# A change to a kernel

A Trainium2 kernel in Tile for eight cores. Each change is traced through the code before it is run; then its result is given, and at the end why.

## The inputs

From the reference program:

~~~python
kernel_name = 'mk_vit_tower_cls_d1_tok_img2048_r4_cd61d4'
~~~

The reference program's inputs, by name, type and shape, before any split over the cores:

~~~text
x: bfloat16 [16, 256, 64, 2]
cls_tok: bfloat16 [1, 1, 512]
L0_tok_log_dt: bfloat16 [256]
L0_tok_B_ri: bfloat16 [256, 64, 2]
L0_tok_inv_A_real: bfloat16 [256, 64]
L0_tok_A_imag: bfloat16 [256, 64]
L0_attn_gamma: bfloat16 [512]
L0_attn_beta: bfloat16 [512]
L0_attn_W_in: bfloat16 [512, 384]
L0_attn_b_in: bfloat16 [384]
L0_attn_W_out: bfloat16 [128, 512]
L0_attn_b_out: bfloat16 [512]
L0_attn_W_skip: bfloat16 [512, 512]
L0_attn_b_skip: bfloat16 [512]
L0_ffn_gate_w: bfloat16 [512, 8]
L0_ffn_w_gate: bfloat16 [8, 512, 352]
L0_ffn_w_up: bfloat16 [8, 512, 352]
L0_ffn_w_down: bfloat16 [8, 352, 512]
L0_ffn_sw_gate: bfloat16 [512, 704]
L0_ffn_sw_up: bfloat16 [512, 704]
L0_ffn_sw_down: bfloat16 [704, 512]
~~~

## The kernel

This version passes the check below. Parts that the changes do not touch are left out, as marked.

~~~python
from concourse import mybir, bass
from concourse.libnrt import PhysicalAddress, get_dma_mask_from_physical, logical_to_physical_core_id
from concourse.masks import make_identity
F32 = mybir.dt.float32
BF16 = mybir.dt.bfloat16
U32 = mybir.dt.uint32
I32 = mybir.dt.int32
ALU = mybir.AluOpType
ACTF = mybir.ActivationFunctionType
AX = mybir.AxisListType
_R = ("core_a", "core_b", "hbm")
def input_shard_spec():
# ... lines 13 to 19 left out
def kernel(tc, ins, outs):
    nc = tc.nc
    V, S, G, T = nc.vector, nc.scalar, nc.gpsimd, nc.tensor
# ... lines 23 to 26 left out
    with es:
        cp = es.enter_context(tc.sbuf_pool(name="const", bufs=1))
        wk = es.enter_context(tc.sbuf_pool(name="work", bufs=2))
        pgu = es.enter_context(tc.psum_pool(name="pgu", bufs=4))
        py_ = es.enter_context(tc.psum_pool(name="py", bufs=2))
        pm = es.enter_context(tc.psum_pool(name="pm", bufs=2))
        ts = contextlib.ExitStack()
        ats = contextlib.ExitStack()
        ap = ats.enter_context(tc.sbuf_pool(name='att', bufs=1, side="right"))
        tp = ts.enter_context(tc.sbuf_pool(name='tok', bufs=1))
        def ps(shape, dt=F32):
            return pm.tile(shape, dt, name="pm", tag="pm")
        def acc(shape, dt=F32):
            return pgu.tile(shape, dt, name="pgu", tag="pgu")
        def psy(shape, dt=F32):
            return py_.tile(shape, dt, name="py", tag="py")
        par = tp.tile([16, 4, 2, 64], BF16, name="par")
        br = tp.tile([16, 2, 64, 2], BF16, name="br")
        ldt = tp.tile([16, 2], BF16, name="ldt")
# ... lines 46 to 50 left out
        xt = tp.tile([128, 4, 128], BF16, name="xt")
        nc.sync.dma_start(out=xt[:], in_=ins["x"].rearrange("c h n r -> (c h) (n r)").rearrange("(i p) f -> p i f", p=128))
        vec = cp.tile([23, 128], BF16, name="vec")
        vrows = [("L0_attn_gamma", 0, 4), ("L0_attn_beta", 4, 8), ("L0_attn_b_in", 8, 11), ("L0_attn_b_out", 15, 19), ("L0_attn_b_skip", 19, 23)]
        for name, r0, r1 in vrows:
            nc.sync.dma_start(out=vec[r0:r1, :], in_=ins[name].rearrange("(k p) -> k p", p=128))
        nc.sync.dma_start(out=vec[11:15, :], in_=ins["cls_tok"].rearrange("a b (k p) -> (a b k) p", p=128))
        b12 = cp.tile([2, 512], BF16, name="b12")
        nc.sync.dma_start(out=b12[0:1], in_=ins["L0_attn_b_out"][:].unsqueeze(0))
        nc.sync.dma_start(out=b12[1:2], in_=ins["L0_attn_b_skip"][:].unsqueeze(0))
        ident = cp.tile([128, 128], BF16, name="ident")
        make_identity(nc, ident[:])
        mhalf = cp.tile([128, 8], F32, name="mhalf")
        G.memset(mhalf[:], -0.5)
        junk = cp.tile([128, 1], F32, name="junk")
        S.activation(junk[:], mhalf[:, 0:1], ACTF.Exp)
        win = ap.tile([128, 4, 384], BF16, name="win")
        nc.sync.dma_start(out=win[:], in_=ins["L0_attn_W_in"].rearrange("(k p) s -> p k s", p=128))
# ... lines 69 to 81 left out
        swd = cp.tile([128, 6, 512], BF16, name="swd")
        def load_expert(e):
            nc.sync.dma_start(out=wg[:, e], in_=ins["L0_ffn_w_gate"][e].rearrange("(k p) s -> p k s", p=128))
            nc.sync.dma_start(out=wu[:, e], in_=ins["L0_ffn_w_up"][e].rearrange("(k p) s -> p k s", p=128))
            nc.sync.dma_start(out=wd[:, e, 0:2], in_=ins["L0_ffn_w_down"][e, 0:256].rearrange("(k p) s -> p k s", p=128))
            nc.sync.dma_start(out=wd[32:128, e, 2], in_=ins["L0_ffn_w_down"][e, 256:352])
        for e in range(6):
            load_expert(e)
        def load_rest(z):
            for e in range(6, 8):
                for w in (wg, wu):
                    G.tensor_copy(w[0:1, e, 0, 0:1], z)
                G.tensor_copy(wd[0:1, e, 0, 0:1], z)
                G.tensor_copy(wd[32:33, e, 2, 0:1], z)
                load_expert(e)
            G.tensor_copy(swd[0:1, 0, 0:1], z)
            G.tensor_copy(swd[64:65, 5, 0:1], z)
            nc.sync.dma_start(out=swd[:, 0:5], in_=ins["L0_ffn_sw_down"][0:640, :].rearrange("(k p) s -> p k s", p=128))
            nc.sync.dma_start(out=swd[64:128, 5], in_=ins["L0_ffn_sw_down"][640:704, :])
        pP = ps([128, 5, 16], BF16)
        for k in range(2):
            T.transpose(pP[:, k], par[:, k].rearrange("g a n -> g (a n)"), ident[0:16, 0:16])
        V.tensor_copy(par[:, 2], br[:, :, :, 0])
        V.tensor_copy(par[:, 3], br[:, :, :, 1])
        ldtb = tp.tile([16, 2, 64], BF16, name="ldtb")
        S.copy(ldtb[:], ldt[:].unsqueeze(2).to_broadcast([16, 2, 64]))
        T.transpose(pP[:, 4], ldtb[:].rearrange("g a n -> g (a n)"), ident[0:16, 0:16])
        for k in range(2, 4):
            T.transpose(pP[:, k], par[:, k].rearrange("g a n -> g (a n)"), ident[0:16, 0:16])
        sm = tp.tile([128, 24, 16], F32, name="sm")
        AR, DT, AI, BR, BI, ZR, ZI, U1, ZI2, U2, DEN, Q, GR, GI, A1, A2, B1, B2, ZQ = range(19)
        f = lambda k: sm[:, k]
        S.activation(f(DT), pP[:, 4], ACTF.Exp)
        S.activation(f(AR), pP[:, 0], ACTF.Exp)
        V.tensor_copy(f(AI), pP[:, 1])
        S.copy(sm[:, BR:BI + 1], pP[:, 2:4])
        S.activation(junk[:], f(AR)[:, 0:1], ACTF.Silu)
        V.scalar_tensor_tensor(f(ZR), f(AR), -0.5, f(DT), ALU.mult, ALU.mult)
        V.scalar_tensor_tensor(f(ZI), f(AI), 0.5, f(DT), ALU.mult, ALU.mult)
        V.tensor_scalar(f(U1), f(ZR), -1.0, 1.0, ALU.mult, ALU.add)
        V.tensor_mul(f(ZI2), f(ZI), f(ZI))
        V.tensor_mul(f(U2), f(U1), f(U1))
        V.tensor_add(f(DEN), f(U2), f(ZI2))
        V.reciprocal(f(DEN), f(DEN))
        V.tensor_mul(f(ZQ), f(ZR), f(ZR))
        V.tensor_add(f(ZQ), f(ZQ), f(ZI2))
        V.tensor_scalar(f(ZQ), f(ZQ), -1.0, 1.0, ALU.mult, ALU.add)
        va = tp.tile([128, 2, 17, 16], F32, name="va")
        G.memset(va[:, 0, 0], 1.0)
        G.memset(va[:, 1, 0], 0.0)
# ... lines 132 to 189 stand in the diff
        hT = ap.tile([128, 4, 16, 32], BF16, name="hT")
        def gen_w(gh):
            gs = slice(8 * gh, 8 * gh + 8)
            cb = ct[:, :, :, gs].rearrange("p a c g -> p (a c) g").unsqueeze(1).to_broadcast([128, 4, 32, 8])
            V.tensor_tensor(w1[gh][:].rearrange("p l a c g -> p l (a c) g"), cb, v0b[:, 0, :, gs].unsqueeze(2).to_broadcast([128, 4, 32, 8]), ALU.mult)
            for a in range(2):
                V.tensor_tensor(w2[gh][:, :, 1 - a], ct[:, a, :, gs].unsqueeze(1).to_broadcast([128, 4, 16, 8]),
                                v0b[:, 2 - a, :, gs].unsqueeze(2).to_broadcast([128, 4, 16, 8]), ALU.mult)
            if gh == 1:
                V.tensor_tensor(w1[gh][:], w1[gh][:], w2[gh][:], ALU.add)
        def gen_v(gh):
            gs = slice(8 * gh, 8 * gh + 8)
            for t, src in enumerate((vab, va2)):
                for pl in range(2):
                    V.tensor_tensor(v1[gh][:, t, pl], src[:, pl, :, gs].unsqueeze(1).to_broadcast([128, 8, 16, 8]),
                                    vbb[:, t, :, gs].unsqueeze(2).to_broadcast([128, 8, 16, 8]), ALU.mult)
        def k_mm(gh):
            ws = (w1, w2) if gh == 0 else (w1,)
            pk = [acc([128, 8, 4, 16]) for _ in range(2)]
            ms = [(t, pl, w) for t in range(2) for pl in range(2) for w in ws]
            for g in range(8):
                for m, (t, pl, w) in enumerate(ms):
                    for a in range(2):
                        pa_ = slice(64 * a, 64 * a + 64)
                        T.matmul(pk[a][:, g], lhsT=v1[gh][pa_, t, pl, :, :, g],
                                 rhs=w[gh][pa_, :, pl, :, g],
                                 start=(m == 0), stop=(m == len(ms) - 1))
            for a in range(2):
# ... lines 218 to 300 stand in the diff
            for j in range(nt):
                V.max(mx[:, j], lg[:, j])
                V.max_index(ix[:, j], mx[:, j], lg[:, j])
            ixf = pool.tile([128, nt, 2], F32, name="ixf" + tag, tag="ixf" + tag)
            V.tensor_copy(ixf[:], ix[:, :, 0:2])
            m12 = pool.tile([128, nt, 2, 8], BF16, name="m12" + tag, tag="m12" + tag)
            V.tensor_tensor(m12[:], iota8[:].unsqueeze(1).unsqueeze(1).to_broadcast([128, nt, 2, 8]), ixf[:].unsqueeze(3).to_broadcast([128, nt, 2, 8]), ALU.is_equal)
            return m12, mx
        def weights(eng, lg, mx, m12, nt, pool, tag, out_):
            dl = pool.tile([128, nt, 9], F32, name="dl" + tag, tag="dl" + tag)
            tt = pool.tile([128, nt, 9], F32, name="tt" + tag, tag="tt" + tag)
            ex = pool.tile([128, nt, 9], F32, name="ex" + tag, tag="ex" + tag)
            sm_ = pool.tile([128, nt], F32, name="sm" + tag, tag="sm" + tag)
            cm = pool.tile([128, nt, 8], F32, name="cm" + tag, tag="cm" + tag)
            eng.tensor_tensor(dl[:, :, 0:8], lg, mx[:, :, 0:1].to_broadcast([128, nt, 8]), ALU.subtract)
            eng.tensor_tensor(dl[:, :, 8], mx[:, :, 1], mx[:, :, 0], ALU.subtract)
            S.activation(tt[:], dl[:], ACTF.Tanh, scale=0.5)
            eng.tensor_scalar(ex[:], tt[:], -1.0, 1.0, ALU.mult, ALU.add)
            V.reciprocal(ex[:], ex[:])
            eng.tensor_scalar(tt[:], tt[:], 1.0, None, ALU.add)
            eng.tensor_tensor(ex[:], tt[:], ex[:], ALU.mult)
            V.tensor_reduce(sm_[:], ex[:, :, 0:8], AX.X, ALU.add)
            V.reciprocal(sm_[:], sm_[:])
            eng.tensor_tensor(cm[:], ex[:, :, 8:9].to_broadcast([128, nt, 8]), m12[:, :, 1], ALU.mult)
            eng.tensor_tensor(cm[:], cm[:], m12[:, :, 0], ALU.add)
# ... lines 326 to 333 stand in the diff
        gx = small([128, 4, 8])
        lgc = small([128, 8])
        hd, hd2, hj, ht, hv = small([128, 4]), small([128, 4]), small([128, 4]), small([128, 2]), small([128, 2])
        def cls_h_mm():
            pyc = acc([128, 4])
            for o in range(4):
                for k in range(4):
                    T.matmul(pyc[:, o:o + 1], lhsT=wskip[:, k, 128 * o:128 * o + 128], rhs=x1c[:, k:k + 1], start=(k == 0), stop=False)
                T.matmul(pyc[:, o:o + 1], lhsT=wout[:, 128 * o:128 * o + 128], rhs=yc[:], start=False, stop=True)
            S.copy(h1c[:], pyc[:])
        def cls_h_add():
            for r0 in (11, 15, 19):
                G.tensor_tensor(h1c[:], h1c[:], vcol[:, r0:r0 + 4], ALU.add)
        def cls_sum(x, q):
            S.activation(hj[:], x, ACTF.Copy, accum_out=ht[:, q:q + 1])
        def cls_sum_mm(q):
            p = acc([128, 1])
            T.matmul(p[:], lhsT=mean[:], rhs=ht[:, q:q + 1], start=True, stop=True)
            S.copy(hv[:, q:q + 1], p[:])
        def cls_center():
            G.tensor_scalar(hd[:], h1c[:], hv[:, 0:1], None, ALU.subtract)
            G.tensor_tensor(hd2[:], hd[:], hd[:], ALU.mult)
        def cls_norm():
            v = hv[:, 1:2]
            G.tensor_scalar(v, v, EPS, None, ALU.add)
            G.tensor_tensor(v, v, mhalf[:, 0:1], ALU.pow)
            G.tensor_scalar(xnc[:], hd[:], v, None, ALU.mult)
# ... lines 361 to 367 stand in the diff
        def cls_route():
            lg1 = lgc[:].unsqueeze(1)
            m12c, mxc = top2(lg1, 1, ap, "c")
            weights(V, lg1, mxc, m12c, 1, ap, "c", cwt[:])
        stri = cp.tile([128, 128], BF16, name="stri")
        G.affine_select(out=stri[:], in_=ones[:], pattern=[[1, 128]], compare_op=ALU.is_gt, fill=0.0, base=0, channel_multiplier=-1)
        iota = cp.tile([128, 128, 8], BF16, name="iota")
        G.iota(iota[:], [[1, 128], [0, 8]], base=0, channel_multiplier=0, allow_small_or_imprecise_dtypes=True)
        eoff = cp.tile([128, 8], F32, name="eoff")
        G.iota(eoff[:], [[128, 8]], base=-1, channel_multiplier=0, allow_small_or_imprecise_dtypes=True)
        tokid = cp.tile([128, 2], F32, name="tokid")
# ... lines 379 to 387 stand in the diff
        pidc = ap.tile([128, 1], F32, name="pidc")
        V.tensor_copy(pidc[:], iota8[:, bass.ds(pid_v, 1)])
        V.memset(wd[0:32, :, 2], 0.0)
        V.memset(swd[0:64, 5], 0.0)
        ts.close()
        mp = es.enter_context(tc.sbuf_pool(name='moe', bufs=1))
        x2T = ap.tile([128, 4, 512], BF16, name="x2T")
        xnT = cp.tile([128, 4, 520], BF16, name="xnT")
        xn = mp.tile([128, 4, 512], BF16, name="xn")
        t1s = cp.tile([128, 4, 512], F32, name="t1s")
        skb = ap.tile([128, 4, 512], BF16, name="skb")
        rs2i = cp.tile([128, 4], F32, name="rs2i")
        cols = lambda i: slice(128 * i, 128 * i + 128)
        ncol = lambda i: slice(128 * i + 8 * (i // 2), 128 * i + 8 * (i // 2) + 128)
        dg = ap.tile([128, 512], F32, name="dg")
        ab = ap.tile([128, 512], F32, name="ab")
        th = ap.tile([128, 512], F32, name="th")
        al = ap.tile([128, 512], F32, name="al")
        ub = ap.tile([128, 512], F32, name="ub")
        hl = ap.tile([128, 2, 256], F32, name="hl")
        pr = ap.tile([128, 2, 256], F32, name="pr")
        yT = ap.tile([128, 512], BF16, name="yT")
        hb1 = ap.tile([128, 1], F32, name="hb1")
        G.tensor_scalar(hb1[:], binc[:, 1:2], 0.5, None, ALU.mult)
        st = [ap.tile([128, 2, 6], F32, name=f"st{a}") for a in range(2)]
        mv = [ap.tile([128, 2, 2], F32, name=f"mv{a}") for a in range(2)]
        q0 = [ap.tile([128, 2], F32, name=f"q0{a}") for a in range(2)]
        q1 = [ap.tile([128, 2], F32, name=f"q1{a}") for a in range(2)]
        r0 = [ap.tile([128, 2], F32, name=f"r0{a}") for a in range(2)]
        r1 = [ap.tile([128, 2], F32, name=f"r1{a}") for a in range(2)]
        nb = [ap.tile([128, 2], F32, name=f"nb{a}") for a in range(2)]
        x2 = [ap.tile([128, 512], BF16, name=f"x2{i}") for i in range(4)]
        ph = [None, None]
        px = [None, None]
        def pre_t(a):
            ph[a] = psy([128, 2, 512], BF16)
            for j in range(2):
                for l in range(4):
                    T.transpose(ph[a][:, j, 128 * l:128 * l + 128], hT[:, l, 8 * a + 4 * j:8 * a + 4 * j + 4].rearrange("p c h -> p (c h)"), ident[:])
        def pre_s(a, js=(0, 1)):
            for j in js:
                V.bn_stats(st[a][:, j], ph[a][:, j])
            if 1 not in js:
                return
            for j in range(2):
                V.bn_aggr(mv[a][:, j], st[a][:, j])
            V.tensor_scalar(q0[a][:], mv[a][:, :, 1], 1.0 + EPS, EPS * EPS, ALU.mult, ALU.add)
            G.tensor_tensor(r0[a][:], q0[a][:], mhalf[:, 0:2], ALU.pow)
        def pre_x(a):
            V.scalar_tensor_tensor(nb[a][:], mv[a][:, :, 0], -1.0, r0[a][:], ALU.mult, ALU.mult)
            S.activation(x2[2 * a][:], ph[a][:, 0], ACTF.Identity, bias=nb[a][:, 0:1], scale=r0[a][:, 0:1])
            V.tensor_scalar(x2[2 * a + 1][:], ph[a][:, 1], mv[a][:, 1, 0:1], r0[a][:, 1:2], ALU.subtract, ALU.mult)
        def pre_xt(a):
            px[a] = [ps([128, 2, 256], BF16) for _ in range(2)]
            for j in (1, 0):
                for l in range(4):
                    T.transpose(px[a][l // 2][:, l % 2, 128 * j:128 * j + 128], x2[2 * a + j][:, 128 * l:128 * l + 128], ident[:])
        def pre_e(a, eng):
            c0 = 256 * a
            if eng is S:
                S.copy(x2T[:, 0:2, c0:c0 + 256], px[a][0][:])
            else:
                V.tensor_copy(x2T[:, 2:4, c0:c0 + 256], px[a][1][:])
        def pre_r(a):
            i0 = 2 * a
            V.tensor_scalar(q1[a][:], mv[a][:, :, 1], EPS, None, ALU.add)
            G.tensor_tensor(r1[a][:], q1[a][:], mhalf[:, 0:2], ALU.pow)
# ... lines 455 to 457 left out
        def gates_mm(a):
            c0, c1 = 256 * a, 256 * a + 256
            pg[a] = [acc([128, 256]) for _ in range(3)]
            for j in (0, 1, 2):
                for k in range(4):
                    T.matmul(pg[a][j][:], lhsT=wing[:, k, 128 * j:128 * j + 128], rhs=x2T[:, k, c0:c1], start=(k == 0), stop=(k == 3))
        def gates_a(a, which):
            c0, c1 = 256 * a, 256 * a + 256
            if 0 in which:
                S.activation(al[:, c0:c1], pg[a][0][:], ACTF.Tanh, bias=hb0[:], scale=0.5)
            if 1 in which:
                S.activation(ub[:, c0:c1], pg[a][1][:], ACTF.Identity, bias=hb1[:], scale=0.5)
            if 2 in which:
                S.activation(th[:, c0:c1], pg[a][2][:], ACTF.Tanh, bias=binc[:, 2:3], scale=1.0)
        def gates_v(cc, a):
            c0, c1 = 256 * a, 256 * a + 256
            dga, aba = dg[:, c0:c1], ab[:, c0:c1]
            V.tensor_scalar(dga, al[:, c0:c1], -0.5, 0.5, ALU.mult, ALU.add)
            V.scalar_tensor_tensor(aba, al[:, c0:c1], 1.0, ub[:, c0:c1], ALU.add, ALU.mult)
# ... lines 477 to 480 left out
            V.tensor_tensor_scan(pr[:, a], dga, pz[:, a], 0.0, ALU.mult, ALU.add)
            V.tensor_tensor_scan(hl[:, a], dga, aba, 0.0, ALU.mult, ALU.add)
            V.tensor_copy(mine[a][:, 0:8], cv(pr)[:, :, 31])
            V.tensor_copy(mine[a][:, 8:16], cv(hl)[:, :, 31])
            inc = cc.remote_dma_broadcast_einops(every[a][:, 1:9], mine[a][:], remote_sem=cc.sems[a], repeat="R p f -> S p R f")
            cc.wait_inc(cc.sems[a], inc, acquire=[every[a][:, 1:9]])
            G.tensor_tensor(al[:, c0:c1], pr[:, a], th[:, c0:c1], ALU.mult)
            G.tensor_tensor(ub[:, c0:c1], hl[:, a], th[:, c0:c1], ALU.mult)
        def skip(i):
# ... lines 490 to 492 left out
            S.activation(skb[:, i], psk[:], ACTF.Copy, scale=rs2i[:, i:i + 1])
        def carry(a):
# ... lines 495 to 497 left out
            V.tensor_copy(cde[:].rearrange("p t c q -> p (t c) q"), every[a][:].rearrange("p q f -> p f q"))
            fc = lambda z: z.rearrange("p c q -> p (c q)")
            V.tensor_tensor_scan(fc(cs[:]), fc(cde[:, 0]), fc(cde[:, 1]), 0.0, ALU.mult, ALU.add)
# ... lines 501 to 503 left out
            V.tensor_tensor(hs.rearrange("p (c h) -> p c h", h=32), al[:, c0:c1].rearrange("p (c h) -> p c h", h=32), cin[:].unsqueeze(2).to_broadcast([128, 8, 32]), ALU.mult)
            V.tensor_tensor(yT[:, c0:c1], hs, ub[:, c0:c1], ALU.add)
# ... lines 506 to 509 left out
        def h1_start(i):
            pA[i] = acc([128, 512])
            T.matmul(pA[i][:], lhsT=ones[0:2, :], rhs=b12[:], start=True, stop=False)
            for l in range(4):
                T.matmul(pA[i][:, 128 * l:128 * l + 128], lhsT=hT[:, l, 4 * i:4 * i + 4].rearrange("p c h -> p (c h)"), rhs=ident[:], start=False, stop=False)
            T.matmul(pA[i][:], lhsT=ident[:], rhs=skb[:, i], start=False, stop=False)
        def fill(n, w=256):
            warm = acc([128, w])
            for _ in range(n):
                T.matmul(warm[:], lhsT=ident[:], rhs=hT[:, 3].rearrange("p c h -> p (c h)")[:, 0:w], start=True, stop=True)
# ... lines 520 to 522 left out
        def h1_s(a):
# ... lines 524 to 529 left out
            V.tensor_scalar(rn[:, i0:i0 + 2], mv2[:, i0:i0 + 2, 1], EPS, None, ALU.add)
            G.tensor_tensor(rn[:, i0:i0 + 2], rn[:, i0:i0 + 2], mhalf[:, 0:2], ALU.pow)
        def h1_x(a):
            i0 = 2 * a
            V.scalar_tensor_tensor(nb2[:, i0:i0 + 2], mv2[:, i0:i0 + 2, 0], -1.0, rn[:, i0:i0 + 2], ALU.mult, ALU.mult)
            S.activation(xn[:, i0], pA[i0][:], ACTF.Identity, bias=nb2[:, i0:i0 + 1], scale=rn[:, i0:i0 + 1])
            V.tensor_scalar(xn[:, i0 + 1], pA[i0 + 1][:], mv2[:, i0 + 1, 0:1], rn[:, i0 + 1:i0 + 2], ALU.subtract, ALU.mult)
            for j in range(2):
                nc.sync.dma_start(out=xd[a][128 * j:128 * j + 128, :], in_=xn[:, i0 + j])
        def h1_t(a):
            i0 = 2 * a
            px[a] = [ps([128, 2, 256], BF16) for _ in range(2)]
            for j in (0, 1):
                for l in range(4):
                    T.transpose(px[a][l // 2][:, l % 2, 128 * j:128 * j + 128], xn[:, i0 + j, 128 * l:128 * l + 128], ident[:])
        def h1_e(a):
            c0 = 264 * a
            S.copy(xnT[:, 0:2, c0:c0 + 256], px[a][0][:])
            V.tensor_copy(xnT[:, 2:4, c0:c0 + 256], px[a][1][:])
        def h1_k(a):
            for i in (2 * a, 2 * a + 1):
                S.copy(t1s[:, i], pA[i][:])
# ... lines 552 to 561 left out
        class Router:
            def __init__(r, a):
                r.a = a
            def logits(r):
                a = r.a
                r.lg = cp.tile([128, 2, 8], F32, name=f"lg{a}")
                pl = ps([128, 2, 8])
# ... lines 569 to 574 left out
                V.tensor_tensor(r.mm[:], r.m12[:, :, 0], r.m12[:, :, 1], ALU.add)
            def ranks(r):
                a, mm = r.a, r.mm
                pp = ps([128, 3, 8])
                T.matmul(pp[:, 0], lhsT=stri[:], rhs=mm[:, 0], start=True, stop=True)
                T.matmul(pp[:, 1], lhsT=ones[:], rhs=mm[:, 0], start=True, stop=False)
                T.matmul(pp[:, 1], lhsT=stri[:], rhs=mm[:, 1], start=False, stop=True)
                T.matmul(pp[:, 2], lhsT=ones[:], rhs=mm[:, 0], start=True, stop=False)
                T.matmul(pp[:, 2], lhsT=ones[:], rhs=mm[:, 1], start=False, stop=True)
                r.posm = wk.tile([128, 2, 8], F32, name="posm", tag="posm")
                V.scalar_tensor_tensor(r.posm[:], pp[:, 0:2], 1.0, mm[:], ALU.add, ALU.mult)
                posb = wk.tile([128, 2, 8], BF16, name="posb", tag="posb")
                if CAP[a] < 128:
                    pk = wk.tile([128, 2, 8], F32, name="pk", tag="pk")
                    V.scalar_tensor_tensor(pk[:], r.posm[:], CAP[a] + 0.5, r.posm[:], ALU.is_lt, ALU.mult)
                    V.tensor_scalar(posb[:], pk[:], -1.0, None, ALU.add)
                else:
                    V.tensor_scalar(posb[:], r.posm[:], -1.0, None, ALU.add)
                V.tensor_scalar(cnt[:, a], pp[:, 2], 128.0 - CAP[a], None, ALU.add)
                r.posb = posb
            def onehot(r, es):
                a = r.a
                n = es.stop - es.start
                for j in range(2):
                    V.tensor_tensor(Pm[a][:, j, :, es], iota[:, :, es], r.posb[:, j, es].unsqueeze(1).to_broadcast([128, 128, n]), ALU.is_equal)
            def weigh(r):
# ... lines 601 to 606 left out
                G.tensor_copy(r.tw[:, :, :, 1], tokid[:].unsqueeze(2).to_broadcast([128, 2, 8]))
# ... lines 608 to 610 left out
                G.tensor_tensor(pq[:], r.posm[:], eoff[:].unsqueeze(1).to_broadcast([128, 2, 8]), ALU.add)
                G.tensor_tensor(px_[:], px_[:], pq[:], ALU.add)
                r.pr4 = wk.tile([128, 2, 2, 8], F32, name="pr4", tag="pr4")
                G.tensor_tensor(r.pr4[:], r.m12[:], px_[:].unsqueeze(2).to_broadcast([128, 2, 2, 8]), ALU.mult)
            def slots(r):
                a = r.a
                pw = ps([128, 8, 2])
# ... lines 618 to 621 left out
                if CAP[a] < 128:
                    V.scalar_tensor_tensor(sw[:, a], cwt[:, 0], last[:, 0:1], pw[:, :, 0], ALU.mult, ALU.add)
# ... lines 624 to 626 left out
                V.tensor_reduce(cf[:], r.pr4[:], AX.X, ALU.add)
# ... lines 628 to 630 left out
        def shared_mm(a, hc):
            c0, n = 264 * a, 257 - a
            s0_ = SCH[hc]
            new = psy if a == 0 and hc % 2 == 0 else acc
# ... lines 635 to 640 left out
            S.activation(sl[:, 0:n], p1[:], ACTF.Silu)
# ... lines 642 to 646 left out
        def gate_up(wgf, wuf, x, g):
            p1, p2 = acc([128, 3, 128]), acc([128, 3, 128])
# ... lines 649 to 654 left out
            S.activation(sl[:], f3(p1), ACTF.Silu)
            V.tensor_tensor(f3(g), f3(p2), sl[:], ALU.mult)
        def fetch(a, e):
            xr = mp.tile([128, 512], BF16, name="xr", tag="xr", bufs=4)
            G.indirect_dma_start(out=xr[:], out_offset=None, in_=xd[a][:, :], in_offset=bass.IndirectOffsetOnAxis(ap=idx[a][:, e:e + 1], axis=0))
            return xr
        def gather(a, e, xr):
            if xr is None:
                pxg = ps([128, 4, 128])
# ... lines 664 to 666 left out
            else:
                pxg = ps([128, 4, 128], BF16)
                for k in range(4):
                    T.transpose(pxg[:, k], xr[:, 128 * k:128 * k + 128], ident[:])
            xgT = wk.tile([128, 4, 128], BF16, name="xgT", tag="xgT", bufs=3)
            if CAP[a] < 128:
                S.copy(xgT[:, :, 0:127], pxg[:, :, 0:127])
                G.tensor_copy(xgT[:, :, 127], xnc[:])
            else:
                S.copy(xgT[:], pxg[:])
# ... lines 677 to 681 left out
        def down(a, e, g):
# ... lines 683 to 685 left out
            ye = mp.tile([128, 512], BF16, name="ye", tag="ye", bufs=3)
# ... lines 687 to 697 left out
        def finish(i):
# ... lines 699 to 701 left out
            for k in range(2):
                T.matmul(po[:], lhsT=ident[:], rhs=yr[i][:, k], start=False, stop=(k == 1))
            V.tensor_tensor(rcv[i][:, 0], po[:], t1s[:, i], ALU.add)
        def ship(cc, tiles):
            for arm in tc.SwitchCoreId([ET.Pool, ET.SP], n=256):
# ... lines 707 to 720 left out
        G.tensor_copy(identf[:], ident[:])
        def cls_out(crow):
            po = psy([1, 512])
            for hc in range(6):
                T.matmul(po[:], lhsT=gsh[:, hc, 256:257], rhs=swd[:, hc], start=(hc == 0), stop=False)
            T.matmul(po[:], lhsT=ones[0:8, 0:1], rhs=crow[:], start=False, stop=False)
            for k in range(4):
                T.matmul(po[:, 128 * k:128 * k + 128], lhsT=h1c[:, k:k + 1], rhs=identf[:], start=False, stop=(k == 3))
            orow = cp.tile([1, 512], BF16, name="orow")
            S.copy(orow[:], po[:])
            nc.sync.dma_start(out=out[:, 0, :].unsqueeze(0), in_=orow[:].unsqueeze(1).to_broadcast([1, 16, 512]))
        def overflow():
            ovf = mp.tile([1, 2], F32, name="ovf")
            V.tensor_reduce(ovf[:, 0:1], cnt[0:1].rearrange("p a e -> p (a e)"), AX.X, ALU.max)
            ovi = mp.tile([1, 2], I32, name="ovi")
            V.tensor_copy(ovi[:, 0:1], ovf[:, 0:1])
            nmax = nc.values_load(ovi[0:1, 0:1], min_val=0, max_val=257)
            with tc.If(nmax > 128, preferred_fallthrough_block=False):
                with tc.For_i(0, 8) as e:
                    dcol = wk.tile([128, 4], F32, name="dcol", tag="dcol")
                    V.tensor_copy(dcol[:], drop[:, :, bass.ds(e, 1)].rearrange("p i o -> p (i o)"))
                    for i in range(4):
                        g = mp.tile([128, 3, 128], BF16, name="gi", tag="gi", bufs=1)
                        ew = lambda w: (lambda k, c: w[:, bass.ds(e, 1), k, c].rearrange("p o c -> p (o c)"))
                        gate_up(ew(wg), ew(wu), lambda k: xnT[:, k, ncol(i)], g)
                        pyy = psy([128, 512])
                        for hc in range(3):
                            T.matmul(pyy[:], lhsT=g[:, hc], rhs=wd[:, bass.ds(e, 1), hc].rearrange("p o c -> p (o c)"), start=(hc == 0), stop=(hc == 2))
                        V.scalar_tensor_tensor(t1s[:, i], pyy[:], dcol[:, i:i + 1], t1s[:, i], ALU.mult, ALU.add)
        rt = [Router(0), Router(1)]
        EV, EA = V, S
        with tc.manual_schedule(engines={ET.PE, ET.DVE, ET.Activation, ET.Pool}):
            with tc.collective(replica_groups=[list(range(8))], shared_outs=[every[a][:, 1:9] for a in range(2)], sems=2) as cc:
                pre_t(0)
                pre_t(1)
                cls_h_mm()
                pre_s(0)
                pre_s(1, (0,))
                cls_h_add()
                fill(8, 512)
                pre_x(0)
                cls_sum(h1c[:], 0)
                pre_s(1, (1,))
                pre_xt(0)
                cls_sum_mm(0)
                pre_e(0, S)
                pre_e(0, V)
                cls_center()
                pre_x(1)
# ... lines 770 to 781 stand in the diff
                cls_norm()
                gates_a(1, (0, 1, 2))
# ... lines 784 to 790 stand in the diff
            carry(0)
            h1_y(0)
            skip(2)
            skip(3)
            h1_s(0)
            h1_x(0)
            fill(2)
            h1_t(0)
            h1_start(2)
            h1_start(3)
            h1_e(0)
            carry(1)
# ... lines 803 to 808 stand in the diff
            shared_mm(0, 1)
            rt[0].onehot(slice(0, 4))
            shared_v(0, 0)
            shared_v(0, 1)
            shared_mm(0, 2)
            h1_s(1)
            shared_v(0, 2)
            seq = [(a, e) for a in range(2) for e in range(8)]
            NP = 4
            xg = {}
            xr = {q: None for q in seq[0:NP]}
            xg[seq[0]] = gather(*seq[0], xr.pop(seq[0]))
            shared_mm(0, 3)
            xg[seq[1]] = gather(*seq[1], xr.pop(seq[1]))
            h1_x(1)
            rt[0].onehot(slice(4, 8))
            shared_v(0, 3)
            h1_t(1)
            h1_e(1)
            h1_k(1)
            shared_mm(0, 4)
            rt[0].weigh()
            shared_v(0, 4)
            shared_mm(0, 5)
            shared_v(0, 5)
            cls_route()
            rt[0].slots()
            gq = {}
        ats.close()
        lp = es.enter_context(tc.sbuf_pool(name='late', bufs=1, side="right"))
        rcv = [lp.tile([128, 8, 512], BF16, name=f"rcv{i}") for i in range(4)]
        def step(n):
            q = seq[n]
            gq[q] = expert_gu(q[1], xg.pop(q))
            if NP <= n + 4 < 16:
                xr[seq[n + 4]] = fetch(*seq[n + 4])
            if n + 2 < 16:
                xg[seq[n + 2]] = gather(*seq[n + 2], xr.pop(seq[n + 2]))
            if n >= 1:
                p = seq[n - 1]
                down(p[0], p[1], gq.pop(p))
        with tc.manual_schedule(engines={ET.PE, ET.DVE, ET.Activation}):
            for n in range(8):
                step(n)
                if n == 0:
                    rt[1].logits()
                if n == 1:
                    rt[1].ranks()
                    rt[1].onehot(slice(0, 8))
                if n == 2:
# ... lines 859 to 862 left out
        with tc.manual_schedule(engines={ET.PE, ET.DVE, ET.Activation}):
# ... lines 864 to 888 left out
~~~

## The check

Each version is built for the chip and then run in the instruction-level simulator with its race detector on. The run must end, and the outputs must be finite and agree with the reference within bounds. A version can fail by a data race, a semaphore race, a deadlock, NaN or inf, wrong values, a read of memory that it has not written, or a refusal by the build. The simulator fills memory that was never written with NaN and refuses most reads of bytes that still belong to an earlier tile. Tile gives a tile its slot at its first write; tiles of one tag take their slots in the order in which the code first writes them, while other ready work may be reordered; a deadlock over slots is found when the kernel is built.

## Change 1, to the kernel above

~~~diff
--- before.py
+++ after.py
@@ -132,58 +132,47 @@
         V.tensor_mul(va[:, 0, 1], f(ZQ), f(DEN))
         V.scalar_tensor_tensor(va[:, 1, 1], f(ZI), 2.0, f(DEN), ALU.mult, ALU.mult)
         def cmul(eng, o, a, b_re, b_im, J, tag):
-            t1 = tp.tile([128, 2, J, 16], F32, name="cm1" + tag, tag="cm1" + tag + str(J), bufs=2)
-            t2 = tp.tile([128, 2, J, 16], F32, name="cm2" + tag, tag="cm2" + tag + str(J), bufs=2)
-            bb = lambda z: z.unsqueeze(1).unsqueeze(1).to_broadcast([128, 2, J, 16])
-            eng.tensor_tensor(t1[:], a, bb(b_re), ALU.mult)
-            eng.tensor_tensor(t2[:], a, bb(b_im), ALU.mult)
-            eng.tensor_tensor(o[:, 0], t1[:, 0], t2[:, 1], ALU.subtract)
-            eng.tensor_tensor(o[:, 1], t1[:, 1], t2[:, 0], ALU.add)
+            t = tp.tile([128, 2, 2, J, 16], F32, name="cm" + tag, tag="cm" + tag + str(J), bufs=2)
+            for q, z in enumerate((b_re, b_im)):
+                eng.tensor_tensor(t[:, q], a, z.unsqueeze(1).unsqueeze(1).to_broadcast([128, 2, J, 16]), ALU.mult)
+            eng.tensor_tensor(o[:, 0], t[:, 0, 0], t[:, 1, 1], ALU.subtract)
+            eng.tensor_tensor(o[:, 1], t[:, 0, 1], t[:, 1, 0], ALU.add)
         vb = tp.tile([128, 2, 9, 16], F32, name="vb")
         vab = tp.tile([128, 2, 16, 16], BF16, name="vab")
         va2 = tp.tile([128, 2, 16, 16], BF16, name="va2")
         vbb = tp.tile([128, 2, 8, 16], BF16, name="vbb")
         pw_ = lambda z, k: (z[:, 0, k], z[:, 1, k])
         ET = mybir.EngineType
-        with tc.manual_schedule(engines={ET.DVE}):
-            for k in (1, 2, 4):
-                cmul(V, va[:, :, 2 * k:2 * k + 1], va[:, :, k:k + 1], *pw_(va, k), 1, "v")
-            cmul(V, vb[:, :, 1:2], va[:, :, 8:9], *pw_(va, 8), 1, "v")
-            G.tensor_copy(vb[:, :, 0], va[:, :, 0])
-            for k in (1, 2, 4):
-                cmul(V, vb[:, :, k + 1:2 * k + 1], vb[:, :, 1:k + 1], *pw_(vb, k), k, "v")
-                cmul(V, va[:, :, 2 * k + 1:4 * k], va[:, :, 1:2 * k], *pw_(va, 2 * k), 2 * k - 1, "v")
-            V.tensor_copy(vbb[:], vb[:, :, 0:8])
-            V.tensor_copy(vab[:], va[:, :, 0:16])
-            V.tensor_scalar(va2[:, 0], va[:, 1, 0:16], -1.0, None, ALU.mult)
-            V.tensor_copy(va2[:, 1], va[:, 0, 0:16])
-        G.tensor_tensor(f(Q), f(DT), f(DEN), ALU.mult)
-        G.tensor_tensor(f(A1), f(BR), f(U1), ALU.mult)
-        G.tensor_tensor(f(A2), f(BI), f(ZI), ALU.mult)
-        G.tensor_tensor(f(B1), f(BR), f(ZI), ALU.mult)
-        G.tensor_tensor(f(B2), f(BI), f(U1), ALU.mult)
-        G.tensor_tensor(f(GR), f(A1), f(A2), ALU.subtract)
-        G.tensor_tensor(f(GI), f(B1), f(B2), ALU.add)
-        v0 = tp.tile([128, 2, 4, 16], F32, name="v0")
-        G.tensor_scalar(f(Q), f(Q), 2.0, None, ALU.mult)
-        G.tensor_tensor(v0[:, 0, 0], f(GR), f(Q), ALU.mult)
-        G.tensor_tensor(v0[:, 1, 0], f(GI), f(Q), ALU.mult)
-        for k in range(3):
-            cmul(G, v0[:, :, k + 1:k + 2], v0[:, :, k:k + 1], *pw_(vb, 8), 1, "g")
-        v0b = tp.tile([128, 3, 4, 16], BF16, name="v0b")
-        G.tensor_copy(v0b[:, 0:2], v0[:])
-        G.tensor_scalar(v0b[:, 2], v0[:, 1], -1.0, None, ALU.mult)
-        pC = acc([128, 4, 2, 4, 32], BF16)
-        for i in range(4):
-            for r in range(2):
-                src = xt[:, i].rearrange("p (n r) -> p r n", r=2)[:, r]
-                for a in range(2):
-                    T.transpose(pC[64 * a:64 * a + 64, i, r].rearrange("p c h -> p (c h)"), src, ident[:])
-        ct = tp.tile([128, 2, 16, 16], BF16, name="ct")
-        for a in range(2):
-            for r in range(2):
-                S.activation(ct[64 * a:64 * a + 64, r].rearrange("p (i c) g -> p i c g", i=4),
-                             pC[64 * a:64 * a + 64, :, r, :, 16 * a:16 * a + 16], ACTF.Copy, scale=1.0 - 2.0 * r)
+        ones = cp.tile([128, 128], BF16, name="ones")
+        G.memset(ones[:], 1.0)
+        mean = cp.tile([128, 128], F32, name="mean")
+        G.memset(mean[:], 1.0 / 512)
+        onef = cp.tile([128, 128], F32, name="onef")
+        G.memset(onef[:], 1.0)
+        iota8 = cp.tile([128, 8], F32, name="iota8")
+        G.iota(iota8[:], [[1, 8]], base=0, channel_multiplier=0, allow_small_or_imprecise_dtypes=True)
+        EPS = 1e-5
+        def small(shape, dt=F32):
+            small.n += 1
+            return ap.tile(shape, dt, name=f"cl{small.n}")
+        small.n = 0
+        def allsum(x, w):
+            p = ps([128, 1])
+            j4, t = small([128, 4]), small([128, 1])
+            S.activation(j4[:], x, ACTF.Copy, accum_out=t[:])
+            T.matmul(p[:], lhsT=w[:], rhs=t[:], start=True, stop=True)
+            r = small([128, 1])
+            S.copy(r[:], p[:])
+            return r
+        def center(x):
+            m = allsum(x, mean)
+            d = small([128, 4])
+            G.tensor_scalar(d[:], x, m[:, 0:1], None, ALU.subtract)
+            d2 = small([128, 4])
+            G.tensor_tensor(d2[:], d[:], d[:], ALU.mult)
+            return d, allsum(d2[:], mean)
+        mine = [ap.tile([128, 16], F32, name=f"mine{a}") for a in range(2)]
+        every = [ap.tile([128, 9, 16], F32, name=f"every{a}") for a in range(2)]
         v1 = [tp.tile([128, 2, 2, 8, 16, 8], BF16, name=f"v1{gh}") for gh in range(2)]
         w1 = [tp.tile([128, 4, 2, 16, 8], BF16, name=f"w1{gh}") for gh in range(2)]
         w2 = [tp.tile([128, 4, 2, 16, 8], BF16, name=f"w2{gh}") for gh in range(2)]
@@ -218,83 +207,96 @@
                 h0 = a * 16 + gh * 8
                 eng = V.tensor_copy if a == 1 and gh == 1 else S.copy
                 eng(hT[:, :, :, h0:h0 + 8].rearrange("p l c g -> p g l c"), pk[a][:])
-        with tc.manual_schedule(engines={ET.DVE, ET.PE, ET.Activation}):
+        with tc.manual_schedule(engines={ET.DVE, ET.PE, ET.Activation, ET.Pool}):
+            pC = acc([128, 4, 2, 4, 32], BF16)
+            for i in range(4):
+                for r in range(2):
+                    src = xt[:, i].rearrange("p (n r) -> p r n", r=2)[:, r]
+                    for a in range(2):
+                        T.transpose(pC[64 * a:64 * a + 64, i, r].rearrange("p c h -> p (c h)"), src, ident[:])
+            ct = tp.tile([128, 2, 16, 16], BF16, name="ct")
+            for a in range(2):
+                for r in range(2):
+                    S.activation(ct[64 * a:64 * a + 64, r].rearrange("p (i c) g -> p i c g", i=4),
+                                 pC[64 * a:64 * a + 64, :, r, :, 16 * a:16 * a + 16], ACTF.Copy, scale=1.0 - 2.0 * r)
+            for k in (1, 2, 4):
+                cmul(V, va[:, :, 2 * k:2 * k + 1], va[:, :, k:k + 1], *pw_(va, k), 1, "v")
+            cmul(V, vb[:, :, 1:2], va[:, :, 8:9], *pw_(va, 8), 1, "v")
+            G.tensor_copy(vb[:, :, 0], va[:, :, 0])
+            for k in (1, 2, 4):
+                cmul(V, vb[:, :, k + 1:2 * k + 1], vb[:, :, 1:k + 1], *pw_(vb, k), k, "v")
+                cmul(V, va[:, :, 2 * k + 1:4 * k], va[:, :, 1:2 * k], *pw_(va, 2 * k), 2 * k - 1, "v")
+            V.tensor_copy(vbb[:], vb[:, :, 0:8])
+            V.tensor_copy(vab[:], va[:, :, 0:16])
+            V.tensor_scalar(va2[:, 0], va[:, 1, 0:16], -1.0, None, ALU.mult)
+            V.tensor_copy(va2[:, 1], va[:, 0, 0:16])
+            pv = ps([128, 24], BF16)
+            T.transpose(pv[:, 0:23], vec[:], ident[0:23, 0:23])
+            vcol = cp.tile([128, 23], F32, name="vcol")
+            S.copy(vcol[:], pv[:, 0:23])
+            betab = cp.tile([128, 4], BF16, name="betab")
+            S.copy(betab[:], pv[:, 4:8])
+            G.tensor_tensor(f(Q), f(DT), f(DEN), ALU.mult)
+            G.tensor_tensor(f(A1), f(BR), f(U1), ALU.mult)
+            G.tensor_tensor(f(A2), f(BI), f(ZI), ALU.mult)
+            G.tensor_tensor(f(B1), f(BR), f(ZI), ALU.mult)
+            G.tensor_tensor(f(B2), f(BI), f(U1), ALU.mult)
+            G.tensor_tensor(f(GR), f(A1), f(A2), ALU.subtract)
+            G.tensor_tensor(f(GI), f(B1), f(B2), ALU.add)
+            v0 = tp.tile([128, 2, 4, 16], F32, name="v0")
+            G.tensor_scalar(f(Q), f(Q), 2.0, None, ALU.mult)
+            G.tensor_tensor(v0[:, 0, 0], f(GR), f(Q), ALU.mult)
+            G.tensor_tensor(v0[:, 1, 0], f(GI), f(Q), ALU.mult)
+            clsc = vcol[:, 11:15]
+            d, v = center(clsc)
+            q = small([128, 2])
+            G.tensor_scalar(q[:, 0:1], v[:], 1.0 + EPS, EPS * EPS, ALU.mult, ALU.add)
+            G.tensor_scalar(q[:, 1:2], v[:], EPS, None, ALU.add)
+            rq = small([128, 2])
+            G.tensor_tensor(rq[:], q[:], mhalf[:, 0:2], ALU.pow)
+            x2c = small([128, 4], BF16)
+            x1c = small([128, 4], BF16)
+            G.tensor_scalar(x2c[:], d[:], rq[:, 0:1], None, ALU.mult)
+            G.tensor_scalar(x1c[:], d[:], rq[:, 1:2], None, ALU.mult)
+            pbi = ps([128, 3])
+            for j in range(3):
+                for k in range(4):
+                    T.matmul(pbi[:, j:j + 1], lhsT=win[:, k, 128 * j:128 * j + 128], rhs=betab[:, k:k + 1], start=(k == 0), stop=(k == 3))
+            binc = cp.tile([128, 3], F32, name="binc")
+            S.copy(binc[:], pbi[:])
+            G.tensor_tensor(binc[:], binc[:], vcol[:, 8:11], ALU.add)
+            hb0 = cp.tile([128, 1], F32, name="hb0")
+            G.tensor_scalar(hb0[:], binc[:, 0:1], 0.5, None, ALU.mult)
+            wing = win
+            for k in range(4):
+                S.activation(wing[:, k], win[:, k], ACTF.Copy, scale=vcol[:, k:k + 1])
+            pgc = ps([128, 3])
+            for j in range(3):
+                for k in range(4):
+                    T.matmul(pgc[:, j:j + 1], lhsT=wing[:, k, 128 * j:128 * j + 128], rhs=x2c[:, k:k + 1], start=(k == 0), stop=(k == 3))
+            gc = small([128, 4])
+            S.activation(gc[:, 0:1], pgc[:, 0:1], ACTF.Tanh, bias=hb0[:], scale=0.5)
+            S.activation(gc[:, 1:2], pgc[:, 1:2], ACTF.Identity, bias=binc[:, 1:2], scale=1.0)
+            S.activation(gc[:, 2:3], pgc[:, 2:3], ACTF.Tanh, bias=binc[:, 2:3], scale=1.0)
+            for k in range(3):
+                cmul(G, v0[:, :, k + 1:k + 2], v0[:, :, k:k + 1], *pw_(vb, 8), 1, "g")
+            v0b = tp.tile([128, 3, 4, 16], BF16, name="v0b")
+            G.tensor_copy(v0b[:, 0:2], v0[:])
+            G.tensor_scalar(v0b[:, 2], v0[:, 1], -1.0, None, ALU.mult)
+            G.tensor_scalar(gc[:, 0:1], gc[:, 0:1], 0.5, 0.5, ALU.mult, ALU.add)
+            s0 = small([128, 1])
+            G.tensor_tensor(s0[:], gc[:, 0:1], gc[:, 1:2], ALU.mult)
+            yc = small([128, 1], BF16)
+            G.tensor_tensor(yc[:], s0[:], gc[:, 2:3], ALU.mult)
+            for a in range(2):
+                G.memset(every[a][:, 0, 0:8], 0.0)
+                G.tensor_copy(every[a][:, 0, 8:16], s0[:].to_broadcast([128, 8]))
             gen_v(0)
             gen_w(0)
             k_mm(0)
             gen_v(1)
             gen_w(1)
             k_mm(1)
-        pv = ps([128, 24], BF16)
-        T.transpose(pv[:, 0:23], vec[:], ident[0:23, 0:23])
-        vcol = cp.tile([128, 23], F32, name="vcol")
-        S.copy(vcol[:], pv[:, 0:23])
-        betab = cp.tile([128, 4], BF16, name="betab")
-        S.copy(betab[:], pv[:, 4:8])
-        pbi = ps([128, 3])
-        for j in range(3):
-            for k in range(4):
-                T.matmul(pbi[:, j:j + 1], lhsT=win[:, k, 128 * j:128 * j + 128], rhs=betab[:, k:k + 1], start=(k == 0), stop=(k == 3))
-        binc = cp.tile([128, 3], F32, name="binc")
-        S.copy(binc[:], pbi[:])
-        G.tensor_tensor(binc[:], binc[:], vcol[:, 8:11], ALU.add)
-        hb0 = cp.tile([128, 1], F32, name="hb0")
-        G.tensor_scalar(hb0[:], binc[:, 0:1], 0.5, None, ALU.mult)
-        wing = win
-        for k in range(4):
-            S.activation(wing[:, k], win[:, k], ACTF.Copy, scale=vcol[:, k:k + 1])
-        ones = cp.tile([128, 128], BF16, name="ones")
-        G.memset(ones[:], 1.0)
-        mean = cp.tile([128, 128], F32, name="mean")
-        G.memset(mean[:], 1.0 / 512)
-        onef = cp.tile([128, 128], F32, name="onef")
-        G.memset(onef[:], 1.0)
-        iota8 = cp.tile([128, 8], F32, name="iota8")
-        G.iota(iota8[:], [[1, 8]], base=0, channel_multiplier=0, allow_small_or_imprecise_dtypes=True)
-        EPS = 1e-5
-        def small(shape, dt=F32):
-            small.n += 1
-            return ap.tile(shape, dt, name=f"cl{small.n}")
-        small.n = 0
-        def allsum(x, w):
-            p = ps([128, 1])
-            j4, t = small([128, 4]), small([128, 1])
-            S.activation(j4[:], x, ACTF.Copy, accum_out=t[:])
-            T.matmul(p[:], lhsT=w[:], rhs=t[:], start=True, stop=True)
-            r = small([128, 1])
-            S.copy(r[:], p[:])
-            return r
-        def center(x):
-            m = allsum(x, mean)
-            d = small([128, 4])
-            G.tensor_scalar(d[:], x, m[:, 0:1], None, ALU.subtract)
-            d2 = small([128, 4])
-            G.tensor_tensor(d2[:], d[:], d[:], ALU.mult)
-            return d, allsum(d2[:], mean)
-        clsc = vcol[:, 11:15]
-        d, v = center(clsc)
-        q = small([128, 2])
-        G.tensor_scalar(q[:, 0:1], v[:], 1.0 + EPS, EPS * EPS, ALU.mult, ALU.add)
-        G.tensor_scalar(q[:, 1:2], v[:], EPS, None, ALU.add)
-        rq = small([128, 2])
-        G.tensor_tensor(rq[:], q[:], mhalf[:, 0:2], ALU.pow)
-        x2c = small([128, 4], BF16)
-        x1c = small([128, 4], BF16)
-        G.tensor_scalar(x2c[:], d[:], rq[:, 0:1], None, ALU.mult)
-        G.tensor_scalar(x1c[:], d[:], rq[:, 1:2], None, ALU.mult)
-        pgc = ps([128, 3])
-        for j in range(3):
-            for k in range(4):
-                T.matmul(pgc[:, j:j + 1], lhsT=wing[:, k, 128 * j:128 * j + 128], rhs=x2c[:, k:k + 1], start=(k == 0), stop=(k == 3))
-        gc = small([128, 4])
-        S.activation(gc[:, 0:1], pgc[:, 0:1], ACTF.Tanh, bias=hb0[:], scale=0.5)
-        S.activation(gc[:, 1:2], pgc[:, 1:2], ACTF.Identity, bias=binc[:, 1:2], scale=1.0)
-        S.activation(gc[:, 2:3], pgc[:, 2:3], ACTF.Tanh, bias=binc[:, 2:3], scale=1.0)
-        G.tensor_scalar(gc[:, 0:1], gc[:, 0:1], 0.5, 0.5, ALU.mult, ALU.add)
-        s0 = small([128, 1])
-        G.tensor_tensor(s0[:], gc[:, 0:1], gc[:, 1:2], ALU.mult)
-        yc = small([128, 1], BF16)
-        G.tensor_tensor(yc[:], s0[:], gc[:, 2:3], ALU.mult)
         def top2(lg, nt, pool, tag):
             mx = pool.tile([128, nt, 8], F32, name="mx" + tag, tag="mx" + tag)
             ix = pool.tile([128, nt, 8], U32, name="ix" + tag, tag="ix" + tag)
@@ -326,8 +328,6 @@
             eng.tensor_tensor(out_, cm[:], sm_[:].unsqueeze(2).to_broadcast([128, nt, 8]), ALU.mult)
         CH = (0, 128, 224)
         SCH = (0, 128, 256, 384, 512, 576)
-        mine = [ap.tile([128, 16], F32, name=f"mine{a}") for a in range(2)]
-        every = [ap.tile([128, 9, 16], F32, name=f"every{a}") for a in range(2)]
         cwt = cp.tile([128, 1, 8], F32, name="cwt")
         h1c = cp.tile([128, 4], F32, name="h1c")
         xnc = cp.tile([128, 4], BF16, name="xnc")
@@ -361,7 +361,7 @@
             G.tensor_tensor(gx[:], gw[:], xnc[:].unsqueeze(2).to_broadcast([128, 4, 8]), ALU.mult)
             G.tensor_copy(xnT[:, :, 256], xnc[:])
         def cls_logits():
-            plc = acc([128, 8])
+            plc = ps([128, 8])
             for k in range(4):
                 T.matmul(plc[:], lhsT=onef[:], rhs=gx[:, k], start=(k == 0), stop=(k == 3))
             S.copy(lgc[:], plc[:])
@@ -379,9 +379,6 @@
         G.iota(tokid[:], [[128, 2]], base=0, channel_multiplier=1, allow_small_or_imprecise_dtypes=True)
         pz = ap.tile([128, 2, 256], F32, name="pz")
         G.memset(pz[:], 0.0)
-        for a in range(2):
-            G.memset(every[a][:, 0, 0:8], 0.0)
-            G.tensor_copy(every[a][:, 0, 8:16], s0[:].to_broadcast([128, 8]))
         last = cp.tile([128, 1], F32, name="last")
         G.affine_select(out=last[:], in_=mean[:, 0:1], pattern=[[0, 1]], compare_op=ALU.is_gt, fill=0.0, base=-126, channel_multiplier=1)
         G.tensor_scalar(last[:], last[:], 512.0, None, ALU.mult)
@@ -770,12 +767,15 @@
                 cls_sum(hd2[:], 1)
                 pre_r(0)
                 pre_r(1)
+                fill(4)
                 gates_mm(0)
                 gates_a(0, (0, 1))
+                fill(3)
                 pre_xt(1)
                 pre_e(1, S)
                 pre_e(1, V)
                 gates_a(0, (2,))
+                fill(3)
                 gates_mm(1)
                 cls_sum_mm(1)
                 gates_v(cc, 0)
@@ -784,7 +784,6 @@
                 gates_v(cc, 1)
             skip(0)
             skip(1)
-            cls_logits()
             h1_start(0)
             h1_start(1)
             fill(4)
@@ -803,6 +802,7 @@
             load_rest(every[1][0:1, 1, 0:1])
             rt[0].logits()
             h1_y(1)
+            cls_logits()
             h1_k(0)
             shared_mm(0, 0)
             rt[0].ranks()
~~~

### Trace

1. Hunks in order.
 - (a) `cmul`: the two tiles `t1`, `t2` become one `t` of `[128, 2, 2, J, 16]`, tag `"cm" + tag + str(J)`, bufs 2.
 - (b) The DVE chain, the Pool chain, the `pC` transposes and `ct` copies leave this spot. `ones`, `mean`, `onef`, `iota8`, `EPS`, `small`, `allsum`, `center`, `mine`, `every` arrive here.
 - (c) The schedule block gains `ET.Pool` and takes in `pC`, `ct`, the powers, `pv`, `vcol`, the class-token chain, `binc`, `wing`, `gc`, `v0`, `yc`, and the `every[a][:, 0]` writes (tags pgu, pm).
 - (d) `plc` moves from `acc` to `ps`.
 - (e) The later `every` writes go.
 - (f) `fill(4)`, `fill(3)`, `fill(3)` are added (tag pgu).
 - (g) `cls_logits()` moves from before `h1_start(0)` to after `h1_y(1)`.

2. (a) Is the complex product still right? `t[:, 0]` is a times b_re and `t[:, 1]` is a times b_im, so `t[:, 0, 0]` = re·b_re, `t[:, 1, 1]` = im·b_im, `t[:, 0, 1]` = im·b_re, `t[:, 1, 0]` = re·b_im. `o[:, 0]` is the difference of the first two and `o[:, 1]` the sum of the last two. Each written slice `t[:, q]` is `[128, 2, J, 16]`, matching the broadcast `z` of `[128, 16]`. For J = 1 the tile is 256 bytes per partition, where before there were two of 128, so the payload does not grow. All four quarters are written before they are read.

3. The powers, first trip: k=1 writes va[2] from va[1]; k=2 va[4]; k=4 va[8]; then vb[1] from va[8]·va[8]. Second loop, k=1: vb[2], va[3]; k=2: vb[3:5], va[5:8]; k=4: vb[5:9], va[9:16]. Pool's `cmul(G, ... *pw_(vb, 8), ...)` reads vb[8], written at k=4, earlier in the code. `vab` reads va 0..15, all written (0 by `G.memset`, 1 before the hunk). This closes on the loop bounds.

4. (b) Does a moved name lose its definition? `small`, `allsum`, `center` are defined before `center(clsc)`; `mhalf`, `ident`, `win`, `vec` come earlier. `allsum` reads `mean`, whose `G.memset` now stands before the block. `gen_w` picks up `ct` and `v0b` as closures, and both exist before `gen_v(0)`. `f`, `sm`, DT, DEN, U1, ZI, BR, BI are set above. `q` in `cmul` is local and cannot overwrite the later `q = small(...)`. `ET` is assigned before the block. No name is read early.

5. (c) Is `win` scaled in place before the bias matmul reads it? The order is `pbi` matmuls on `win`, then `S.activation(wing[:, k], win[:, k], ...)`, then the `pgc` matmuls on `wing`. Tile tracks the write-after-read and the later read, so the trace order is what counts, and it is unchanged. `binc` and `hb0` also precede the `gc` activations. `x1c` and `x2c` are written before `pgc` and `cls_h_mm`. Values stand.

6. With four engines in fixed order, can they wait in a cycle? Each data dependency in the block points backwards in the code. For example Pool's `G.tensor_scalar(d[:], x, m...)` waits for ACT's `S.copy(r[:], p[:])`, which waits for PE's matmul on `mean`, which waits for ACT's accumulator. All these lie earlier in the code. Only a slot whose release lies later in the code could close a cycle.

7. pm has 2 slots. First writes: `pP`, `pv`, mean `p`, variance `p`, `pbi`, `pgc`. `pP`'s last reader is `S.copy(sm[:, BR:BI + 1], pP[:, 2:4])`, before the block. `pv` is read by `vcol` and `betab` before the first `p` is written; `clsc` is in SBUF, so it does not hold `pv`. Each `p` ends at its own `S.copy`, `pbi` at `S.copy(binc...)`, `pgc` at the three `gc` activations. One is live at a time inside the block.

8. pgu has 4 slots: `pC`, then two `pk` for gh=0 and two for gh=1. The fifth needs `pC`, read fully by the four `ct` activations, or an older `pk`, read at the end of its `k_mm`. `pC` is 1024 bf16 = 2048 bytes, one bank. No wait goes forward.

9. Operands on Pool in the block, among them `vcol`, `v`, `d`, `rq`, `binc`, `gc`, `s0`, are all SBUF tiles; PSUM sources `pv`, `pbi`, `pgc`, `p` are read by ScalarE only. The Trainium skill's PSUM page bars GpSimd from PSUM; none of these lines does that. The `pv` transpose of 23 bf16 columns is an odd count, for which that page says the half-word after the last is zeroed. That is column 23 of a 24-wide tile, which nobody reads.

10. (e) `every[a][:, 0, 0:8]` and `[8:16]` are written in the block, after `s0`. Does anything reach them later? The remote broadcast targets `every[a][:, 1:9]`, also the `shared_outs`, so row 0 is disjoint. `carry` copies all nine rows, row 0 included, afterwards. `mine` is written only in `gates_v`. Being earlier than the collective only widens the distance. Semaphore waits and increments in `gates_v` keep their order.

11. (f) pgu in the collective block. `pyc` ends at `S.copy(h1c...)`; `warm` has no reader; `cls_sum_mm(0)`'s `p` ends at its copy. Then `fill(4)` takes one, `gates_mm(0)` three: at most four live. `gates_a(0, (0, 1))` frees two. `fill(3)` needs one, and the former `warm` is done. `gates_a(0, (2,))` frees the last. The next `fill(3)` takes one, `gates_mm(1)` three, and `cls_sum_mm(1)` one: pg[1] holds three, and the fourth is the finished `warm`. Each request finds a slot released by earlier code. Under strict rotation the result is the same: slots 3 | 0,1,2 | 3 | 0 | 1,2,3 | 0.

12. What does `fill` read? `ident` and `hT[:, 3]`, 256 of 512 columns, written by the copies in `k_mm(0)` and `k_mm(1)`, which cover h0 = 0, 8, 16, 24. It writes 256 fp32 = 1 KiB with `start=True`, and nobody reads it. On PE it sits between matmuls to other tiles, and two live tiles never share a bank.

13. (d, g) At the new place four pgu tiles are live: `pA[0]`, `pA[1]` until `h1_k(0)`, `pA[2]`, `pA[3]` later. An `acc` there would need a slot freed only by the following `h1_k(0)`. The change uses `ps`, so the pm count matters: `h1_t(0)` takes two, both read by `h1_e(0)`, earlier. `rt[0].logits()` takes `pl`; its middle lines are left out, but the printed end computes `r.mm` from the routing result. Even with `pl` still live, `plc` is the second of two. `plc` ends at `S.copy(lgc[:], plc[:])`. `ranks` then takes `pp` in a slot that is free by then, `plc`'s if no other.

14. Are `plc`'s inputs and reader in place? `gx` is written in `cls_norm`, `onef` before the first block. `lgc` is read by `cls_route()`, much later, before `rt[0].slots()` uses `cwt`. `gx` and `lgc` live in `ap`, closed only at `ats.close()`. Pool's wait on `every[1]` in `load_rest` follows `cls_norm`, so it cannot hold `gx` back. No cycle.

15. The riskiest new access is `plc` in the 2-slot pm pool amid four live `pA` tiles; `h1_e(0)` before it and its own `S.copy` close it. The second is the three `fill` tiles, closed by the count in step 11. Lines left out (`skip`, part of `logits`) are not altered by the diff. No fault was found, so the forecast is a pass.

Verdict before the run: it passes the check (chance of passing: 90 in 100).

### Result

The version passed the check.

## Why change 1 passed

A near version deadlocked:

~~~text
concourse.bass_interp.DeadlockException: Deadlock detected!
Tile pgu_1080 (needed by I-1081, InstMatmult from kernel.py::366) is waiting for a slot of tag 'pgu' (without tag= or offset=, a tile's tag is its name) of pool 'pgu' (bufs=4); all of that tag's slots are held by pgu_1011, pgu_1018, pgu_945, pgu_952.
If the tiles on a line above must be live at the same time, raise bufs= for their tag or give some of them another tag.
Core 0, ins I-1082, InstMatmult from kernel.py::366 deadlocked waiting for instruction I-1081, InstMatmult from kernel.py::366 to start in instruction I-1082
[cut]
~~~

From that version to this one:

~~~diff
--- before.py
+++ after.py
@@ -362,5 +362,5 @@
             G.tensor_copy(xnT[:, :, 256], xnc[:])
         def cls_logits():
-            plc = acc([128, 8])
+            plc = ps([128, 8])
             for k in range(4):
                 T.matmul(plc[:], lhsT=onef[:], rhs=gx[:, k], start=(k == 0), stop=(k == 3))
~~~

The place most likely to break is `cls_logits()`, which this change moves to just after `h1_y(1)`. Four accumulators from `pA[i] = acc([128, 512])` are then open. `pA[0]` and `pA[1]` are released only by `h1_k(0)`, which comes next in the code. `pA[2]` and `pA[3]` last until `h1_k(1)`, later still. Together they fill tag `pgu` (bufs=4).

The near version asked for `plc = acc([128, 8])` there. Its message says `pgu_1080`, needed by I-1081, waits while `pgu_945`, `pgu_952`, `pgu_1011` and `pgu_1018` hold every slot; each pair stands seven numbers apart, which fits one tile and its six matmuls in `h1_start`, so these are the four `pA` tiles. The cycle follows from the fixed order. The `plc` matmul waits for a slot, `S.copy(lgc[:], plc[:])` waits for that matmul, and the releasing `S.copy(t1s[:, i], pA[i][:])` stands behind it on ScalarE.

`plc = ps([128, 8])` takes tag `pm` instead, whose two `px` tiles from `h1_t(0)` were read by `h1_e(0)` earlier. In the kernel before the change `acc` was safe, because `cls_logits()` stood before `h1_start(0)`, when no `pA` tile existed.

The rule comes from the message and the code: under a manual schedule, a tile must not need a slot whose release follows its own reader on the same engine.

On a chip. No chip run of this version is shown, and a pass in the simulator leaves that open.

The trace in hindsight. The forecast was right. Step 13 decided it: it counted four live `pgu` tiles at the new place, said an `acc` there would need a slot freed only by the following `h1_k(0)`, and closed the doubt with `ps`. The near run failed exactly that way. The counts hold on recount: five `pgu` tiles before the collective block over four slots, six `pm` tiles through `pgc`, 256 bytes for `t` at J = 1, and rotation 3 | 0,1,2 | 3 | 0 | 1,2,3 | 0 when `pyc` is counted as slot 0. Step 13 left open when `pl` in `rt[0].logits()` is released, since its middle lines are left out. The pass settles that no slot cycle arises there, and none at the three added `fill` calls.

To carry over. When a call that takes a PSUM tile moves within a manually scheduled block, count the live tiles of its tag at the new place, and check that a slot's releasing read stands before the new tile's first write in the code.
